# A change to a kernel

A Trainium2 kernel in raw Bass. Each change is traced through the code before it is run; then its result is given, and at the end why.

## The inputs

The reference program's inputs, by name, type and shape:

~~~text
x: float32 [8, 256, 256]
ctx_1024: float32 [8, 256, 256]
L0_xattn_Wq: float32 [256, 256]
L0_xattn_bq: float32 [256]
L0_xattn_Wk: float32 [256, 256]
L0_xattn_bk: float32 [256]
L0_xattn_Wv: float32 [256, 256]
L0_xattn_bv: float32 [256]
L0_xattn_Wo: float32 [256, 256]
L0_xattn_bo: float32 [256]
L0_ffn_router_w1: float32 [256, 128]
L0_ffn_router_w2: float32 [128, 16]
L0_ffn_w1: float32 [16, 256, 512]
L0_ffn_w2: float32 [16, 256, 512]
L0_ffn_w3: float32 [16, 512, 256]
L1_xattn_Wq: float32 [1024, 256]
L1_xattn_bq: float32 [1024]
L1_xattn_Wk: float32 [1024, 256]
L1_xattn_bk: float32 [1024]
L1_xattn_Wv: float32 [1024, 256]
L1_xattn_bv: float32 [1024]
L1_xattn_Wo: float32 [256, 1024]
L1_ffn_router_w: float32 [8, 256]
L1_ffn_w1: float32 [256, 3072]
L1_ffn_w2: float32 [3072, 256]
L2_ffn_ln_gamma: float32 [256]
L2_ffn_ln_beta: float32 [256]
L2_ffn_fc1_q: int32 [256, 1024]
L2_ffn_fc1_scales: float32 [2, 1024]
L2_ffn_fc1_bias: float32 [1024]
L2_ffn_fc2_q: int32 [1024, 256]
L2_ffn_fc2_scales: float32 [8, 256]
L2_ffn_fc2_bias: float32 [256]
L3_xattn_in_proj_weight: float32 [768, 256]
L3_xattn_in_proj_bias: float32 [768]
L3_xattn_out_proj_weight: float32 [256, 256]
L3_xattn_out_proj_bias: float32 [256]
L3_ffn_weight: float32 [256, 256]
L3_ffn_bias: float32 [256]
~~~

## The kernel

This version passes the check below. Parts that the changes do not touch are left out, as marked.

~~~python
from contextlib import ExitStack
import concourse.bass as bass
from concourse import mybir
P = 128
F32 = mybir.dt.float32
F32R = mybir.dt.float32r
I32 = mybir.dt.int32
U32 = mybir.dt.uint32
ALU = mybir.AluOpType
ACT = mybir.ActivationFunctionType
AX = mybir.AxisListType
B, S, D = 8, 256, 256
TILES = B * S // P
KC = D // P
TB = S // P
EPS = 1e-5
BANK = 512
def first(n):
    return isinstance(n, int) and n == 0
def after(engine, sem, n):
    if not (isinstance(n, int) and n <= 0):
        engine.wait_ge(sem, n)
# ... lines 23 to 26 left out
        last = nc.vector.bn_stats(buf.stats[:, j, :], src[:, tile0 + j, :])
# ... lines 28 to 31 left out
        last = nc.vector.bn_aggr(buf.mv[:, j, :], buf.stats[:, j, :])
# ... lines 33 to 35 left out
def norm_rstd(nc, pool, chip, sem, buf, n, count):
    pool.wait_ge(sem["veps"], count + 1)
    nc.gpsimd.tensor_tensor(buf.rstd[:, 0:n], buf.veps[:, 0:n], chip.minus_half[:, 0:n], ALU.pow).then_inc(sem["rstd"], 1)
def norm_apply(nc, dve, src, sem, buf, tile0, n, count, out, sem_out):
    dve.wait_ge(sem["rstd"], count + 1)
    for j in range(n):
        last = nc.vector.tensor_scalar(out[:, j, :], src[:, tile0 + j, :], buf.mv[:, j, 0:1], buf.rstd[:, j:j + 1],
                                       ALU.subtract, ALU.mult)
# ... lines 44 to 58 left out
def norm_buffers(nc, ctx, stage, n):
    buf = Bufs()
    buf.stats = ctx.enter_context(nc.sbuf_tensor(f"{stage}_stats", [P, n, 6], F32))
    buf.mv = ctx.enter_context(nc.sbuf_tensor(f"{stage}_mv", [P, n, 2], F32))
    buf.veps = ctx.enter_context(nc.sbuf_tensor(f"{stage}_veps", [P, n], F32))
    buf.rstd = ctx.enter_context(nc.sbuf_tensor(f"{stage}_rstd", [P, n], F32))
    return buf
def head_attention(nc, chip, stage, w, prefetch):
    H, HD = 16, 64
    SCALE = HD ** -0.5
    E = H * HD
    NCH = E // P
    HPC = P // HD
    NU = NCH * TB
    NB = 2
    NPROB = 4
    NPB = 3
    LAG = 3
    VSTEP = P + HD
    CPR = BANK // S
    NKQ = NCH // CPR
    NV = TB * E // BANK
    STEP = {"hT": 6, ("k", 0): 7, ("q", 0): 8, ("k", 1): 9, ("q", 1): 10, ("k", 2): 11, ("v", 0): 12, ("q", 2): 13, ("v", 1): 14,
            ("k", 3): 15, ("q", 3): NU, ("v", 2): NU + LAG, ("v", 3): NU + LAG + 1}
# ... lines 83 to 94 left out
    def rounds_at(s, b, more, delay=0):
        if first(b):
            own = [name for name in rounds if name in FIRST_STEP and FIRST_STEP[name] + delay == s]
        else:
            own = [name for name in rounds if STEP[name] + delay == NU + s]
        return [(name, b) for name in own] + [(name, b + 1) for name in rounds if more and STEP[name] + delay == s]
    with ExitStack() as ctx:
        def sb(name, shape, dt=F32):
            return ctx.enter_context(nc.sbuf_tensor(f"{stage}_{name}", shape, dt))
        def pb(name, shape):
            return ctx.enter_context(nc.psum_tensor(f"{stage}_{name}", shape, F32))
        nb = norm_buffers(nc, ctx, stage, TB)
        hn = sb("hn", [P, TB, D])
        hT_hi, hT_lo = sb("hT_hi", [P, KC, S], F32R), sb("hT_lo", [P, KC, S], F32R)
        ctxT = sb("ctxT", [P, KC, S])
        ctx_hi, ctx_lo = sb("ctx_hi", [P, KC, S], F32R), sb("ctx_lo", [P, KC, S], F32R)
        k_hi = sb("k_hi", [P, H, S], F32R)
        k_lo = sb("k_lo", [P, H, S], F32R)
        q2 = sb("q2", [P, H, S], F32R)
        vb = sb("vb", [P, TB, (NCH - 1) * HPC * P + HPC * VSTEP])
        prob = sb("prob", [P, NPROB, 2, S])
        probT = sb("probT", [P, 2, KC, 2, S])
        oT = sb("oT", [P, NCH, TB, P])
        nmax = sb("nmax", [P, NPROB, 2])
        rsum = sb("rsum", [P, NPROB, 2])
        rinv = sb("rinv", [P, NPROB, 2])
        ps_score = [pb(f"score{i}", [P, 2, S]) for i in range(NB)]
        ps_T = [pb(f"T{i}", [P, KC, 2, P]) for i in range(2)]
        ps_o = pb("o", [P, S])
# ... lines 124 to 130 stand in the diff
        def projected(f, name):
            r = rounds.index(name)
            return proj[r % NPB], f * PER[r % NPB] + r // NPB + 1
        def consumed(f, name):
            if name == "hT":
                return sem["hT_lo"], f + 1
            what, i = name
            if what == "v":
                return sem["vb"], f * NV + i + 1
            return sem[what + "_lo"], f * NCH + (i + 1) * CPR
        block = ctx.enter_context(nc.Block())
        @block.sync
        def _(sp):
            def context(f):
                if not first(f):
                    sp.wait_ge(sem["ctx_lo"], f)
                for kc in range(KC):
                    sp.dma_start(ctxT[:, kc, :], chip.ctxT_dram[kc * P:(kc + 1) * P, bass.ds(f * S, S)]).then_inc(sem["ctx"], 16)
            tiles = chip.x_rows.rearrange("(t p) d -> p t d", p=P)
            context(0)
            sp.dma_start(chip.x[:, 0:TB, :], tiles[:, 0:TB, :]).then_inc(sem["x"], 16)
            sp.dma_start(chip.x[:, TB:TILES, :], tiles[:, TB:TILES, :]).then_inc(sem["x_rest"], 16)
            context(1)
            n = prefetch.beside(sp, sem["wload"])
            with sp.Fori(2, B) as f:
                context(f)
            sp.wait_ge(sem["vb"], B * NV)
            n += prefetch.behind(sp, sem["wload"])
            sp.wait_ge(sem["wload"], 16 * n)
        @block.tensor
        def _(pe):
            def claim(f, name):
# ... lines 163 to 165 left out
                elif not first(f):
                    last_of_bank = rounds[r::NPB][-1]
                    pe.wait_ge(*consumed(f - 1, last_of_bank))
                    if r == OUT:
                        after(pe, sem["xadd"], f - 1)
                return ps_p[r % NPB]
            def front(f, name):
                if name == "hT":
                    pe.wait_ge(sem["hn"], f + 1)
                else:
                    if first(f) and name[1] == 0:
# ... lines 177 to 188 left out
                elif name[0] == "v":
# ... lines 190 to 193 left out
                                                start=(n == 0), stop=(n == len(passes) - 1))
                else:
                    hi, lo = (ctx_hi, ctx_lo) if name[0] == "k" else (hT_hi, hT_lo)
                    passes = [(wt, x, kc) for wt, x in ((W_hi, hi), (W_hi, lo), (W_lo, hi)) for kc in range(KC)]
                    for o in range(CPR):
                        c = name[1] * CPR + o
                        for n, (wt, x, kc) in enumerate(passes):
                            last = nc.tensor.matmul(ps[:, o * S:(o + 1) * S], wt[:, kc, c * P:(c + 1) * P], x[:, kc, :],
                                                    start=(n == 0), stop=(n == len(passes) - 1))
                last.then_inc(projected(f, name)[0], 1)
            def scores(b, u):
                c, hh, qt = unit(u)
                if qt == 0:
                    pe.wait_ge(sem["k_lo"], b * NCH + c + 1)
                    pe.wait_ge(sem["k_copy"], b * H + hh[1] + 1)
                    pe.wait_ge(sem["q_lo"], b * NCH + c + 1)
                after(pe, sem["prob"], b * NU + u + 1 - NB)
                for i in range(2):
                    q = q2[:, hh[i], qt * P:(qt + 1) * P]
                    nc.tensor.matmul(ps_score[u % NB][:, i, :], q, k_hi[:, hh[i], :], start=True, stop=False)
# ... lines 214 to 222 stand in the diff
            def weighted_values(b, c):
                if c % (NCH // 2) == 0:
                    pe.wait_ge(sem["vb"], b * NV + (1 if c == 0 else 2) * TB)
                pe.wait_ge(sem["probT"], b * NU + TB * (c + 1))
                after(pe, sem["oT"], b * NCH + c)
                for kc in range(KC):
                    for i in range(2):
                        at = (2 * c + i) * P + i * HD
                        last = nc.tensor.matmul(ps_o[i * HD:(i + 1) * HD, :], vb[:, kc, at:at + HD], probT[:, c % 2, kc, i, :],
                                                start=(kc == 0), stop=(kc == KC - 1))
                last.then_inc(sem["pv"], 1)
            def output(b):
                pe.wait_ge(sem["oT"], (b + 1) * NCH)
                held = rounds[OUT::NPB][-1]
                pe.wait_ge(*consumed(b + 1 if not isinstance(b, int) or b < B - 1 else b, held))
                after(pe, sem["xadd"], b)
                for qt in range(TB):
                    for c in range(NCH):
                        last = nc.tensor.matmul(ps_p[OUT][:, qt * D:(qt + 1) * D], oT[:, c, qt, :], w.WoT[:, c, :],
                                                start=(c == 0), stop=(c == NCH - 1))
                last.then_inc(sem["out"], 1)
            def batch(b, more):
                for s in range(NU):
                    scores(b, s)
                    if s >= LAG:
                        transposes(b, s - LAG)
                    elif not first(b):
                        transposes(b - 1, NU + s - LAG)
                    if s == OUT_STEP and not first(b):
                        output(b - 1)
                    if s > LAG and (s - LAG) % TB == 0:
                        weighted_values(b, (s - LAG) // TB - 1)
                    elif s <= LAG and (NU + s - LAG) % TB == 0 and not first(b):
                        weighted_values(b - 1, (NU + s - LAG) // TB - 1)
                    for name, f in rounds_at(s, b, more):
                        front(f, name)
# ... lines 259 to 261 left out
            batch(0, True)
            with pe.Fori(1, B - 1) as b:
                batch(b, True)
            batch(B - 1, False)
            for u in range(NU - LAG, NU + 1):
                if u < NU:
# ... lines 268 to 272 left out
        def _(dve):
            def weights_low(what):
                W, W_hi, W_lo = weights[what]
                dve.wait_ge(sem["w_hi"], SPLIT.index(what) + 1)
                if what == "q":
                    nc.vector.tensor_scalar(w.bq, w.bq, SCALE, None, ALU.mult).then_inc(sem["bq"], 1)
                    nc.vector.scalar_tensor_tensor(W_lo, W, SCALE, W_hi.bitcast(F32), ALU.mult, ALU.subtract).then_inc(sem["w_lo"], 1)
# ... lines 280 to 288 left out
            def low_part(what, f, c):
                if c % CPR == 0:
                    dve.wait_ge(sem[what + "_hi"], f * NCH + c + CPR)
                k, o = rounds.index((what, c // CPR)) % NPB, c % CPR
# ... lines 293 to 298 left out
            def place_v(f, i):
                if first(f) and i == 0:
# ... lines 301 to 303 left out
                for c in range(BANK // P):
                    at = half * BANK + c * P
                    to = at // P * HPC * P
                    last = nc.vector.tensor_tensor(
                        vb[:, j, to:to + HPC * VSTEP].rearrange("p (h s) -> p h s", s=VSTEP)[:, :, 0:HD],
                        ps_p[k][:, c * P:(c + 1) * P].rearrange("p (h d) -> p h d", d=HD),
                        w.bv[:, at:at + P].rearrange("p (h d) -> p h d", d=HD), ALU.add)
                last.then_inc(sem["vb"], 1)
            def read_round(f, name):
                if name == "hT":
                    hT_low(f)
                elif name[0] == "v":
                    place_v(f, name[1])
                else:
                    for c in range(name[1] * CPR, (name[1] + 1) * CPR):
                        low_part(name[0], f, c)
            def largest(b, u):
                dve.wait_ge(sem["score"], b * NU + u + 1)
                nc.vector.tensor_reduce(nmax[:, u % NPROB, :], ps_score[u % NB][:, :, :], AX.X, ALU.max, negate=True).then_inc(sem["nmax"], 1)
            def normalise(b, u):
# ... lines 324 to 332 stand in the diff
                nc.vector.tensor_tensor(xt, xt, ps_p[OUT][:, :].rearrange("p (j d) -> p j d", j=TB), ALU.add).then_inc(sem["xadd"], 1)
            def batch(b, more):
                for s in range(NU):
                    largest(b, s)
                    for name, f in rounds_at(s, b, more, delay=1):
                        read_round(f, name)
                    if s >= 1:
                        normalise(b, s - 1)
                    elif not first(b):
                        normalise(b - 1, NU - 1)
                    if more and s == 0:
                        if first(b):
                            dve.wait_ge(sem["x_rest"], 16)
                        norm_stats(nc, dve, chip.x, sem, nb, (b + 1) * TB, TB, b + 1)
                    if more and s == 2:
                        norm_apply(nc, dve, chip.x, sem, nb, (b + 1) * TB, TB, b + 1, hn, sem["hn"])
                    if s == OUT_STEP + 1 and not first(b):
                        add(b - 1)
                    if more and s == CTX_STEP:
                        context_low(b + 1)
            weights_low("k")
            dve.wait_ge(sem["x"], 16)
            norm_stats(nc, dve, chip.x, sem, nb, 0, TB, 0)
            norm_apply(nc, dve, chip.x, sem, nb, 0, TB, 0, hn, sem["hn"])
# ... lines 357 to 362 left out
            batch(0, True)
            with dve.Fori(1, B - 1) as b:
                batch(b, True)
            batch(B - 1, False)
            normalise(B - 1, NU - 1)
            add(B - 1)
        @block.scalar
        def _(act):
# ... lines 371 to 376 left out
            def context_high(f):
                act.wait_ge(sem["ctx"], 16 * KC * (f + 1))
                if not first(f):
# ... lines 380 to 384 left out
            def high_part(what, f, c):
                act.wait_ge(*projected(f, (what, c // CPR)))
                if what == "q" and first(f) and c == 0:
                    act.wait_ge(sem["bq"], 1)
                k, o = rounds.index((what, c // CPR)) % NPB, c % CPR
# ... lines 390 to 394 left out
            def read_round(f, name):
                if name == "hT":
                    hT_high(f)
                elif name[0] in "kq":
                    for c in range(name[1] * CPR, (name[1] + 1) * CPR):
                        high_part(name[0], f, c)
            def exponentials(b, u):
                act.wait_ge(sem["nmax"], b * NU + u + 1)
                for i in range(2):
                    last = nc.scalar.activation(prob[:, u % NPROB, i, :], ps_score[u % NB][:, i, :], ACT.Exp,
                                                bias=nmax[:, u % NPROB, i:i + 1], accum_out=rsum[:, u % NPROB, i:i + 1])
                last.then_inc(sem["prob"], 1)
            def keep_probT(b, u):
                c, hh, qt = unit(u)
                act.wait_ge(sem["T"], b * NU + u + 1)
                if qt == 0:
                    after(act, sem["pv"], b * NCH + c - 1)
                nc.scalar.copy(probT[:, c % 2, :, :, qt * P:(qt + 1) * P], ps_T[u % 2][:, :, :, :]).then_inc(sem["probT"], 1)
            def keep_output(b, c):
                act.wait_ge(sem["pv"], b * NCH + c + 1)
                nc.scalar.copy(oT[:, c, :, :], ps_o[:, :].rearrange("p (q s) -> p q s", q=TB)).then_inc(sem["oT"], 1)
            def batch(b, more):
                for s in range(NU):
                    for name, f in rounds_at(s, b, more, delay=1):
                        read_round(f, name)
                    if s >= LAG:
                        keep_probT(b, s - LAG)
                    elif not first(b):
                        keep_probT(b - 1, NU + s - LAG)
                    exponentials(b, s)
                    if s > LAG and (s - LAG) % TB == 0:
                        keep_output(b, (s - LAG) // TB - 1)
                    elif s <= LAG and (NU + s - LAG) % TB == 0 and not first(b):
                        keep_output(b - 1, (NU + s - LAG) // TB - 1)
                    if more and s == CTX_STEP:
                        context_high(b + 1)
            weights_high("k")
            context_high(0)
            weights_high("q")
            act.wait_ge(sem["zeros"], 1)
            for h in range(2):
                own, other = rows(h)
                last = nc.scalar.copy(k_lo[other, :, :].rearrange("p (c h) s -> p c h s", h=2)[:, :, h, :],
                                      vb[other, 0, 0:NCH * S].rearrange("p (c s) -> p c s", s=S))
            last.then_inc(sem["zeros"], 1)
            for name in early:
                read_round(0, name)
            weights_high("v")
            batch(0, True)
            with act.Fori(1, B - 1) as b:
                batch(b, True)
            batch(B - 1, False)
            for u in range(NU - LAG, NU + 1):
                if u < NU:
                    keep_probT(B - 1, u)
                if u % TB == 0:
                    keep_output(B - 1, u // TB - 1)
# ... lines 452 to 458 stand in the diff
                        own, other = rows(h)
                        nc.gpsimd.tensor_tensor(k_hi[other, h, :], k_hi[own, h, :].bitcast(F32), k_lo[own, h ^ 1, :].bitcast(F32),
                                                ALU.add).then_inc(sem["k_copy"], 1)
                        pool.wait_ge(sem["k_copy"], f * H + h + 1)
            nc.gpsimd.memset(vb[:, :, :], 0.0).then_inc(sem["zeros"], 1)
            norm_rstd(nc, pool, chip, sem, nb, TB, 0)
# ... lines 465 to 477 stand in the diff
    E = H * HD
    NCH = E // P
    NPAIR = H // 2
    NT = B * NPAIR
    PPU = 4
    NUNIT = NT // PPU
    UPB = NPAIR // PPU
    PPG = 2
    NG = NT // PPG
    GPB = NPAIR // PPG
    RING = 4
    NPT = 4
    NO = 4
    NV = 3
    NPROJ = 3
    LAG = 7
    HALF = 64
    K1, K2 = 3 * HD, 3 * HD + 2
    STRIP = 2 * HD
    STATS, APPLY, CTX = -14, -13, -9
# ... lines 498 to 519 left out
    def rounds_at(s):
        return [(kind, n) for at, o, kind, n in EVENTS if at == s]
# ... lines 522 to 524 left out
    with ExitStack() as ctx:
        def sb(name, shape, dt=F32):
            return ctx.enter_context(nc.sbuf_tensor(f"{stage}_{name}", shape, dt))
        def pb(name, shape):
            return ctx.enter_context(nc.psum_tensor(f"{stage}_{name}", shape, F32))
        nb = norm_buffers(nc, ctx, stage, TB)
# ... lines 531 to 536 left out
        k_hi, k_lo, q_hi, q_lo = (sb(n, [P, NCH, S], F32R) for n in ("k_hi", "k_lo", "q_hi", "q_lo"))
        qa, ka = (sb(n, [P, RING, PPU, S], F32R) for n in ("qa", "ka"))
        vb = sb("vb", [P, NV, TB, H, STRIP])
        probT = sb("probT", [P, NPT, 2, KC, S])
        osb = sb("osb", [P, NO, S])
        on = sb("on", [P, 2, TB, P])
        oT = sb("oT", [P, NCH, TB, P])
        nmax = sb("nmax", [P, 2, TB, 2 * PPU])
        m_hi, m_lo = (sb(n, [2 * PPU, 2, S], F32R) for n in ("m_hi", "m_lo"))
        rinv = sb("rinv", [P, 2, 2 * TB * PPU])
# ... lines 547 to 554 left out
        sem = stage_semaphores(nc, chip, stage,
                               "stats aggr veps rstd hn ones bq W_hi W_lo ctx ctx_hi ctx_lo xbias wload late x_next x_rest "
                               "hTp qp kp vp mTp OTp BTp outp hT_hi hT_lo q_hi q_lo k_hi k_lo vb m_hi m_lo rinv on oT xadd "
                               "score nmax st exp pv osb qrow0 qrow1 qrow2 qrow3 krow0 krow1 krow2 krow3 mrow0 mrow1"
                               + (" l_stats l_aggr l_veps l_rstd l_hn amax qscale iscale v grid unit low big t_ up upp step rows_ "
                                  "XTp linp kept l_xbias l_xadd stored" if linear else ""))
        l_sem = {name: sem["l_" + name] for name in "stats aggr veps rstd hn".split()} if linear else None
        projected = {"hT": "hTp", "q": "qp", "k": "kp", "v": "vp", "mT": "mTp", "OT": "OTp", "BT": "BTp", "out": "outp", "XT": "XTp", "lin": "linp"}
        consumed = {"hT": "hT_lo", "q": "q_lo", "k": "k_lo", "v": "vb", "mT": "m_lo", "OT": "on", "BT": "oT", "out": "xadd", "XT": "kept", "lin": "l_xadd"}
# ... lines 564 to 572 left out
        def _(sp):
# ... lines 574 to 577 left out
            def place(kind, u):
                f, c = divmod(u, UPB)
                hi, lo, to = (q_hi, q_lo, qa) if kind == "q" else (k_hi, k_lo, ka)
# ... lines 581 to 609 left out
        def _(pe):
            def project(kind, n):
# ... lines 612 to 620 left out
                elif kind in "qkv":
# ... lines 622 to 636 left out
                elif kind == "mT":
                    pe.wait_ge(sem["nmax"], 2 * PPU * (n + 1))
                    for qt in range(TB):
                        last = nc.tensor.transpose(ps[0:2 * PPU, qt * P:(qt + 1) * P], nmax[:, n % 2, qt, :], chip.ident[:, :])
                elif kind == "OT":
# ... lines 642 to 646 left out
                elif kind == "BT":
                    pe.wait_ge(sem["on"], n + 1)
                    for qt in range(TB):
                        last = nc.tensor.transpose(ps[:, qt * P:(qt + 1) * P], on[:, n % 2, qt, :], chip.ident[:, :])
                elif kind == "XT":
# ... lines 652 to 655 left out
                elif kind == "lin":
# ... lines 657 to 660 left out
                else:
                    if n == 0 and late:
                        pe.wait_ge(sem["late"], 16 * len(late))
                    pe.wait_ge(sem["oT"], NCH * (n + 1))
                    for qt in range(TB):
                        for c in range(NCH):
                            last = nc.tensor.matmul(ps[:, qt * D:(qt + 1) * D], oT[:, c, qt, :], w.WoT[:, c, :], start=(c == 0), stop=(c == NCH - 1))
                last.then_inc(sem[projected[kind]], 1)
            def scores_and_shifted(T, t, i):
                o = 1 - i
                now, behind = 0 <= T < NT, 0 <= t < NT
                if now:
# ... lines 673 to 676 left out
                    if T > 0:
                        pe.wait_ge(sem["nmax"], 2 * (T - 1) + i + 1)
# ... lines 679 to 693 left out
                if now:
                    last_s.then_inc(sem["score"], 1)
                if behind:
                    last_t.then_inc(sem["st"], 1)
            def weighted_values(n):
                f, g = divmod(n, GPB)
                if g == 0:
                    pe.wait_ge(sem["vb"], f + 1)
                pe.wait_ge(sem["exp"], 2 * PPG * (n + 1))
                after(pe, sem["osb"], n)
                for kc in range(KC):
                    for r in range(2 * PPG):
                        last = nc.tensor.matmul(ps_o[r * STRIP:(r + 1) * STRIP, :], vb[:, f % NV, kc, 4 * g + r, :],
                                                probT[:, (PPG * n + r // 2) % NPT, r % 2, kc, :], start=(kc == 0), stop=(kc == KC - 1))
                last.then_inc(sem["pv"], 1)
            for T in range(FIRST, LAST):
                t = T - LAG
                scores_and_shifted(T, t, 0)
                for this in rounds_at(T):
# ... lines 713 to 717 left out
        def _(dve):
            def weights_low(kind):
                W, hi, lo = weights[kind]
                dve.wait_ge(sem["W_hi"], "kqv".index(kind) + 1)
                if kind == "q":
                    nc.vector.tensor_scalar(w.bq, w.bq, SCALE, None, ALU.mult).then_inc(sem["bq"], 1)
                    nc.vector.scalar_tensor_tensor(lo, W, SCALE, hi[:, :, :].bitcast(F32), ALU.mult, ALU.subtract).then_inc(sem["W_lo"], 1)
# ... lines 725 to 730 left out
            def low_part(kind, f):
                lo, hi, bias = (k_lo, k_hi, w.bk) if kind == "k" else (q_lo, q_hi, w.bq)
# ... lines 733 to 736 left out
                for c in range(NCH):
# ... lines 738 to 745 left out
            def normalise(u):
                dve.wait_ge(sem["OTp"], u + 1)
                heads = bank("OT", u)[:, :].rearrange("p (n s) -> p n s", s=STRIP)
                nc.vector.reciprocal(rinv[:, u % 2, :], heads[:, :, HD]).then_inc(sem["rinv"], 1)
                after(dve, sem["BTp"], u - 1)
                dve.wait_ge(sem["rinv"], u + 1)
                nc.vector.tensor_tensor(on[:, u % 2, :, :].rearrange("p q (h d) -> p (q h) d", d=HD), heads[:, :, 0:HD],
                                        rinv[:, u % 2, :].unsqueeze(2).to_broadcast([P, 2 * TB * PPU, HD]), ALU.mult).then_inc(sem["on"], 1)
            def largest(t, i):
# ... lines 755 to 757 left out
                dve.wait_ge(sem["score"], 2 * t + i + 1)
                nc.vector.tensor_reduce(nmax[:, u % 2, :, i * PPU + j], ps_s[i][:, :, :], AX.X, ALU.max, negate=True).then_inc(sem["nmax"], 1)
            def add(b):
# ... lines 761 to 764 left out
                nc.vector.tensor_tensor(xt, xt, bank("out", b)[:, :].rearrange("p (j d) -> p j d", j=TB), ALU.add).then_inc(sem["xadd"], 1)
            def read_round(kind, n):
                if kind == "hT":
                    hT_low(n)
                elif kind in "qk":
                    low_part(kind, n)
                elif kind == "mT":
                    maxima_low(n)
                elif kind == "OT":
                    normalise(n)
                elif kind == "out":
                    add(n)
                elif kind == "lin":
# ... lines 778 to 783 left out
            def quantise(i, k):
                src = (linear.W if i == 0 else l_hn[:, :, :]).rearrange("p j (n k) -> p j n k", k=BLOCK)
                blocks = lambda ap: ap.rearrange("p (j n) -> p j n", j=TB)
                if k == 0 and i > 0:
                    dve.wait_ge(sem["xadd"], i)
                    norm_stats(nc, dve, chip.x, l_sem, lb, (i - 1) * TB, TB, i - 1)
                elif k == 2 and i == B:
                    dve.wait_ge(sem["v"], i)
                    norm_apply(nc, dve, chip.x, l_sem, lb, (i - 1) * TB, TB, i - 1, l_hn, sem["l_hn"])
                elif k == 3:
                    if i == 0:
                        dve.wait_ge(sem["wload"], 32)
# ... lines 796 to 800 left out
                    nc.vector.tensor_scalar(qscale[:, :], amax[:, :], 1.0 / TOP, TINY, ALU.mult, ALU.max).then_inc(sem["qscale"], 1)
                elif k == 4:
# ... lines 803 to 805 left out
                    nc.vector.tensor_tensor(v[:, :, :].rearrange("p j (n k) -> p j n k", k=BLOCK), src,
                                            blocks(iscale[:, :]).unsqueeze(3).to_broadcast([P, TB, NBLK // TB, BLOCK]), ALU.mult).then_inc(sem["v"], 1)
                elif k == 5:
# ... lines 809 to 812 left out
                    nc.vector.tensor_scalar(grid[:, :, :], grid[:, :, :], 1.0, 1.0 / 8, ALU.max, ALU.mult).then_inc(sem["unit"], 1)
                elif k == 6:
                    dve.wait_ge(sem["unit"], i + 1)
                    nc.vector.scalar_tensor_tensor(low[:, :, :], grid[:, :, :], -0.5, v[:, :, :], ALU.mult, ALU.add).then_inc(sem["low"], 1)
                    dve.wait_ge(sem["low"], i + 1)
                    nc.vector.scalar_tensor_tensor(t_[:, :, :], grid[:, :, :], ROUND, low[:, :, :], ALU.mult, ALU.add).then_inc(sem["big"], 1)
                elif k == 7:
                    dve.wait_ge(sem["big"], i + 1)
                    nc.vector.scalar_tensor_tensor(t_[:, :, :], grid[:, :, :], -ROUND, t_[:, :, :], ALU.mult, ALU.add).then_inc(sem["t_"], 1)
                    dve.wait_ge(sem["t_"], i + 1)
                    nc.vector.tensor_tensor(up[:, :, :], t_[:, :, :], low[:, :, :], ALU.is_lt).then_inc(sem["up"], 1)
                elif k == 8 and i == B:
                    dve.wait_ge(sem["up"], i + 1)
                    nc.vector.tensor_tensor(up[:, :, :], up[:, :, :], grid[:, :, :], ALU.mult).then_inc(sem["upp"], 1)
# ... lines 827 to 830 left out
                    nc.vector.tensor_tensor(rows_[:, :, :].rearrange("p j (n k) -> p j n k", k=BLOCK), t_[:, :, :].rearrange("p j (n k) -> p j n k", k=BLOCK),
                                            blocks(qscale[:, :]).unsqueeze(3).to_broadcast([P, TB, NBLK // TB, BLOCK]), ALU.mult).then_inc(sem["rows_"], 1)
            for T in range(FIRST, LAST + 1):
                if 0 <= T < NT:
                    largest(T, 0)
                for this in rounds_at(T - 1):
# ... lines 837 to 843 left out
                for f in range(B):
                    if T == 8 * f + STATS:
                        if f == 1 and x_rest:
                            dve.wait_ge(sem["x_next"], 16)
                        if f == 2 and x_rest:
                            dve.wait_ge(sem["x_rest"], 16)
                        norm_stats(nc, dve, chip.x, sem, nb, f * TB, TB, f)
                    if T == 8 * f + APPLY:
                        after(dve, sem["hTp"], f)
                        norm_apply(nc, dve, chip.x, sem, nb, f * TB, TB, f, hn, sem["hn"])
# ... lines 854 to 859 left out
        def _(act):
# ... lines 861 to 874 left out
            def high_part(kind, f):
                hi, bias = (k_hi, w.bk) if kind == "k" else (q_hi, w.bq)
# ... lines 877 to 880 left out
                for c in range(NCH):
# ... lines 882 to 885 left out
            def keep_v(f):
# ... lines 887 to 889 left out
                after(act, sem["pv"], GPB * (f - NV + 1))
                nc.scalar.copy(vb[:, f % NV, :, :, 0:HD], bank("v", f)[:, :].rearrange("p (j h d) -> p j h d", j=TB, d=HD)).then_inc(sem["vb"], 1)
# ... lines 892 to 905 left out
            def keep_oT(u):
# ... lines 907 to 911 left out
                nc.scalar.activation(oT[:, c, :, :], bank("BT", u)[:, 0:S].rearrange("p (q s) -> p q s", q=TB), ACT.Identity,
                                     bias=w.bv[:, c:c + 1]).then_inc(sem["oT"], 1)
            def keep_output(n):
                act.wait_ge(sem["pv"], n + 1)
                after(act, sem["OTp"], (n - NO) // 2 + 1)
                nc.scalar.copy(osb[:, n % NO, :], ps_o[:, :]).then_inc(sem["osb"], 1)
            def exponentials(t, i):
                act.wait_ge(sem["st"], 2 * t + (1 - i) + 1)
                after(act, sem["pv"], (t - NPT) // PPG + 1)
                nc.scalar.activation(probT[:, t % NPT, i, :, :], ps_t[i][:, :, :], ACT.Exp).then_inc(sem["exp"], 1)
            def read_round(kind, n):
                if kind == "hT":
                    hT_high(n)
                elif kind in "qk":
                    high_part(kind, n)
                elif kind == "v":
                    keep_v(n)
                elif kind == "mT":
                    maxima_high(n)
                elif kind == "BT":
                    keep_oT(n)
                elif kind == "XT":
# ... lines 934 to 938 left out
            for dst, src in x_rest[:1]:
# ... lines 940 to 942 left out
            for dst, src in x_rest[1:]:
                act.dma_start(dst, src).then_inc(sem["x_rest"], 16)
            for T in range(FIRST, LAST + 1):
# ... lines 946 to 951 left out
                for this in rounds_at(T - 1):
# ... lines 953 to 958 left out
                for kind, n in rounds_at(T - 1):
# ... lines 960 to 965 left out
                for kind, n in rounds_at(T - 1):
                    if kind == "mT":
                        place_maxima(n, 1)
                if T == (STATS if linear else NPAIR):
                    loads = prefetch(act, sem["wload"])
            act.wait_ge(sem["wload"], 16 * loads)
        @block.gpsimd
        def _(pool):
# ... lines 974 to 985 left out
            def linear_norm(n):
                norm_rstd(nc, pool, chip, l_sem, lb, TB, n)
# ... lines 988 to 994 left out
            def linear_bias(n):
                pool.wait_ge(sem["l_hn"], n + 1)
                xt = chip.x[:, n * TB:(n + 1) * TB, :]
                nc.gpsimd.tensor_tensor(xt, xt, linear.bias.unsqueeze(1).to_broadcast([P, TB, D]), ALU.add).then_inc(sem["l_xbias"], 1)
            def scale_rows(i):
                pool.wait_ge(sem["up"], i + 1)
                nc.gpsimd.tensor_tensor(up[:, :, :], up[:, :, :], grid[:, :, :], ALU.mult).then_inc(sem["upp"], 1)
# ... lines 1002 to 1009 left out
            for T in range(FIRST, LAST + 1):
                for f in range(B):
                    if T == 8 * f + STATS:
                        norm_rstd(nc, pool, chip, sem, nb, TB, f)
# ... lines 1014 to 1017 left out
                if T == FIRST:
                    nc.gpsimd.memset(ka[:, :, :, :].bitcast(F32), 1.0).then_inc(sem["ones"], 1)
                    nc.gpsimd.memset(vb[:, :, :, :, :], 1.0).then_inc(sem["ones"], 1)
# ... lines 1021 to 1027 left out
def expert_choice_ffn(nc, chip, stage, w, prefetch):
    E, CAP, FF = 16, 64, 512
    RH = 128
    NF = FF // P
# ... lines 1032 to 1036 left out
    with ExitStack() as ctx:
        def sb(name, shape, dt=F32):
            return ctx.enter_context(nc.sbuf_tensor(f"{stage}_{name}", shape, dt))
        def pb(name, shape):
            return ctx.enter_context(nc.psum_tensor(f"{stage}_{name}", shape, F32))
        nb = norm_buffers(nc, ctx, stage, GT)
# ... lines 1043 to 1045 left out
        prob = sb("prob", [P, S])
        nmax = sb("nmax", [P, 1])
        rsum = sb("rsum", [P, 1])
        rinv = sb("rinv", [P, 1])
# ... lines 1050 to 1072 left out
        sem = stage_semaphores(nc, chip, stage,
                   "stats aggr veps rstd hn hTp hT hidden routerT logit top next nmax exp slotp slot "
                   "saved rows_due gathered0 gathered1 rowsTp rowsT up gate y y_hi y_lo rowsT_lo W_hi W_lo down weighted added wload raw")
# ... lines 1076 to 1082 left out
        def _(sp):
# ... lines 1084 to 1092 left out
            prefetch(sp, sem["wload"])
# ... lines 1094 to 1173 left out
        def _(dve):
            def choose():
# ... lines 1176 to 1181 left out
                nc.vector.tensor_reduce(nmax[:, :], ps_logit[:, 0, :], AX.X, ALU.max, negate=True).then_inc(sem["nmax"], 1)
# ... lines 1183 to 1217 left out
            def products(e, q, more):
                for f in range(NF):
# ... lines 1220 to 1222 left out
                    nc.vector.tensor_tensor(y[:, f % 2, :], gate[:, f % 2, :], ps_value[f % 2][:, :], ALU.mult).then_inc(sem["y"], 1)
# ... lines 1224 to 1246 left out
            with dve.Fori(0, GROUPS) as g:
                norm_stats(nc, dve, chip.x, sem, nb, g * GT, GT, g)
                norm_apply(nc, dve, chip.x, sem, nb, g * GT, GT, g, hn[:, bass.ds(g * GT, GT), :], sem["hn"])
# ... lines 1250 to 1258 left out
        def _(act):
# ... lines 1260 to 1301 left out
            act.wait_ge(sem["nmax"], 1)
            nc.scalar.activation(prob[:, :], ps_logit[:, 0, :], ACT.Exp, bias=nmax[:, :], accum_out=rsum[:, :]).then_inc(sem["exp"], 1)
# ... lines 1304 to 1309 left out
        def _(pool):
# ... lines 1311 to 1337 left out
            with pool.Fori(0, GROUPS) as g:
                norm_rstd(nc, pool, chip, sem, nb, GT, g)
# ... lines 1340 to 1351 left out
def context_attention(nc, chip, stage, prefetch):
    with ExitStack() as ctx:
        def sb(name, shape, dt=F32):
            return ctx.enter_context(nc.sbuf_tensor(f"{stage}_{name}", shape, dt))
        def pb(name, shape):
            return ctx.enter_context(nc.psum_tensor(f"{stage}_{name}", shape, F32))
        nb = norm_buffers(nc, ctx, stage, TB)
# ... lines 1359 to 1362 left out
        prob = sb("prob", [P, TB, S])
        probT = sb("probT", [P, KC, TB, P])
        nmax = sb("nmax", [P, TB])
        rsum = sb("rsum", [P, TB])
        rinv = sb("rinv", [P, TB])
# ... lines 1368 to 1371 left out
        sem = stage_semaphores(nc, chip, stage, "stats aggr veps rstd hn hTp hT score nmax prob T probT rinv out xadd ctxT ctxr wload")
        block = ctx.enter_context(nc.Block())
        @block.sync
        def _(sp):
# ... lines 1376 to 1385 left out
            prefetch(sp, sem["wload"])
        @block.tensor
        def _(pe):
# ... lines 1389 to 1395 left out
            def scores(f):
                pe.wait_ge(sem["ctxT"], 16 * KC * (f + 1))
                pe.wait_ge(sem["hT"], f + 1)
                after(pe, sem["prob"], f)
# ... lines 1400 to 1403 left out
                last.then_inc(sem["score"], 1)
            def transpose_prob(b):
                pe.wait_ge(sem["prob"], b + 1)
                after(pe, sem["probT"], b)
# ... lines 1408 to 1410 left out
                last.then_inc(sem["T"], 1)
            def values(b):
                pe.wait_ge(sem["ctxr"], 16 * (b + 1))
                pe.wait_ge(sem["probT"], b + 1)
                after(pe, sem["xadd"], b)
# ... lines 1416 to 1429 left out
        def _(dve):
            def stats(f):
                norm_stats(nc, dve, chip.x, sem, nb, f * TB, TB, f)
            def norm(f):
                after(dve, sem["hTp"], f)
                norm_apply(nc, dve, chip.x, sem, nb, f * TB, TB, f, hn, sem["hn"])
            def largest(f):
                dve.wait_ge(sem["score"], f + 1)
                nc.vector.tensor_reduce(nmax[:, :], ps_s[:, :, :], AX.X, ALU.max, negate=True).then_inc(sem["nmax"], 1)
            def add(b):
                dve.wait_ge(sem["prob"], b + 1)
                after(dve, sem["xadd"], b)
                nc.vector.reciprocal(rinv[:, :], rsum[:, :]).then_inc(sem["rinv"], 1)
                dve.wait_ge(sem["rinv"], b + 1)
# ... lines 1444 to 1447 left out
                last.then_inc(sem["xadd"], 1)
# ... lines 1449 to 1461 left out
        def _(act):
            def keep_hT(f):
                act.wait_ge(sem["hTp"], f + 1)
                after(act, sem["score"], f)
                nc.scalar.mul(hT[:, :, :], ps_h[:, :, :], float(D) ** -0.5).then_inc(sem["hT"], 1)
            def keep_prob(b):
                act.wait_ge(sem["nmax"], b + 1)
                after(act, sem["T"], b)
                after(act, sem["rinv"], b)
# ... lines 1471 to 1473 left out
                last.then_inc(sem["prob"], 1)
            def keep_probT(b):
                act.wait_ge(sem["T"], b + 1)
                nc.scalar.copy(probT[:, :, :, :], ps_T[:, :, :, :]).then_inc(sem["probT"], 1)
# ... lines 1478 to 1485 left out
        def _(pool):
            chip.sems.clear_last_stage(nc)
            with pool.Fori(0, B) as f:
                norm_rstd(nc, pool, chip, sem, nb, TB, f)
GT = 4
GN = GT * P
GROUPS = TILES // GT
def quantised_ffn(nc, chip, stage, w, prefetch):
    F = 1024
    NF = F // P
    with ExitStack() as ctx:
        def sb(name, shape, dt=F32):
            return ctx.enter_context(nc.sbuf_tensor(f"{stage}_{name}", shape, dt))
        def pb(name, shape):
            return ctx.enter_context(nc.psum_tensor(f"{stage}_{name}", shape, F32))
        na = norm_buffers(nc, ctx, stage + "a", GT)
        nb = norm_buffers(nc, ctx, stage + "b", GT)
# ... lines 1503 to 1515 left out
        sa = stage_semaphores(nc, chip, stage + "a", "stats aggr veps rstd h")
        sem = stage_semaphores(nc, chip, stage, "stats aggr veps rstd hn hTp hT hT_hi hT_lo dequant W_hi W_lo half_b2 up y y_hi y_lo down hb xres xadd wload")
# ... lines 1518 to 1521 left out
        def _(sp):
            prefetch(sp, sem["wload"])
        @block.tensor
        def _(pe):
# ... lines 1526 to 1541 left out
            def down(g):
                for t in range(GT):
                    if t % 2 == 0:
                        after(pe, sem["xadd"], g * 2 + t // 2 - 1)
# ... lines 1546 to 1566 left out
        def _(dve):
# ... lines 1568 to 1577 left out
            def norm_x(g):
# ... lines 1579 to 1581 left out
                norm_stats(nc, dve, h, sem, nb, 0, GT, g)
            def norm_h(g):
                after(dve, sem["hTp"], g * KC)
                norm_apply(nc, dve, h, sem, nb, 0, GT, g, hn, sem["hn"])
            def add(g):
                dve.wait_ge(sem["xres"], g + 1)
                for i in range(2):
                    dve.wait_ge(sem["down"], g * 2 + i + 1)
                    xt = chip.x[:, bass.ds(g * GT + 2 * i, 2), :]
                    nc.vector.scalar_tensor_tensor(xt, ps_z[i][:, :, :], 0.5, xt, ALU.mult, ALU.add).then_inc(sem["xadd"], 1)
            nc.vector.tensor_scalar(half_b2[:, :], w.b2, 0.5, None, ALU.mult).then_inc(sem["half_b2"], 1)
# ... lines 1593 to 1602 left out
            nc.vector.scalar_tensor_tensor(W[0][:, :, :], w.q1, -128.0, w.s1, ALU.add, ALU.mult).then_inc(sem["dequant"], 1)
# ... lines 1604 to 1606 left out
            nc.vector.scalar_tensor_tensor(W[1][:, :, :], w.q2, -128.0, w.s2, ALU.add, ALU.mult).then_inc(sem["dequant"], 1)
# ... lines 1608 to 1643 left out
        def _(pool):
            chip.sems.clear_last_stage(nc)
            pool.wait_ge(sem["half_b2"], 1)
            with pool.Fori(0, GROUPS) as g:
                norm_rstd(nc, pool, chip, sa, na, GT, g)
                norm_rstd(nc, pool, chip, sem, nb, GT, g)
                pool.wait_ge(sem["hn"], g + 1)
                nc.gpsimd.tensor_tensor(h[:, :, :], h[:, :, :], half_b2[:, :].unsqueeze(1).to_broadcast([P, GT, D]), ALU.add).then_inc(sem["hb"], 1)
# ... lines 1652 to 1654 left out
def top2_experts(nc, chip, stage, w):
    WIDTHS = [256] * 4 + [512] * 4
    E = len(WIDTHS)
    NF = [n // P for n in WIDTHS]
    F0 = [sum(NF[:e]) for e in range(E)]
    NCH = sum(NF)
    NU = 4
    with ExitStack() as ctx:
        def sb(name, shape, dt=F32):
            return ctx.enter_context(nc.sbuf_tensor(f"{stage}_{name}", shape, dt))
        def pb(name, shape):
            return ctx.enter_context(nc.psum_tensor(f"{stage}_{name}", shape, F32))
        nb = norm_buffers(nc, ctx, stage, GT)
# ... lines 1668 to 1673 left out
        score = sb("score", [P, GT, E])
# ... lines 1675 to 1688 left out
        sem = stage_semaphores(nc, chip, stage, "stats aggr veps rstd hn hTp hT zeros router route scoreT scorep score top weight up relu y y_hi y_lo W_hi W_lo hT_lo down xadd")
# ... lines 1690 to 1697 left out
        def _(pe):
            def transpose_h(g):
                pe.wait_ge(sem["hn"], g + 1)
                for kc in range(KC):
                    after(pe, (sem["scoreT"], sem["score"])[kc], g)
# ... lines 1703 to 1718 left out
            def up(g, e):
                if first(g):
                    pe.wait_ge(sem["W_lo"], e + 1)
                for c in range(F0[e], F0[e] + NF[e]):
                    after(pe, sem["relu"], g * NCH + c + 1 - NU)
# ... lines 1724 to 1728 left out
            def down(g, e):
                for t in range(GT):
                    if t % 2 == 0:
                        after(pe, sem["xadd"], (g * E + e) * 2 + t // 2 - 1)
                    for f in range(NF[e]):
                        if t == 0:
                            pe.wait_ge(sem["y_lo"], g * NCH + F0[e] + f + 1)
# ... lines 1736 to 1761 left out
        def _(dve):
            def norm(g):
                norm_stats(nc, dve, chip.x, sem, nb, g * GT, GT, g)
                after(dve, sem["hTp"], g * KC)
                norm_apply(nc, dve, chip.x, sem, nb, g * GT, GT, g, hn, sem["hn"])
            def choose(g, place):
# ... lines 1768 to 1775 left out
                if place == 0:
                    dve.wait_ge(sem["scorep"], g + 1)
                    nc.vector.tensor_copy(score[:, :, :], ps_h[1][:, :].rearrange("p (j e) -> p j e", j=GT)[:, :, 0:E]).then_inc(sem["score"], 1)
                    dve.wait_ge(sem["score"], g + 1)
# ... lines 1780 to 1797 left out
                nc.vector.tensor_tensor(key[:, :, :], onehot[1][:, :, :], spread(share[1][:, :]), ALU.mult).then_inc(sem["weight"], 1)
# ... lines 1799 to 1810 left out
            def low(g, e, c):
                dve.wait_ge(sem["y_hi"], g * NCH + c + 1)
                nc.vector.tensor_tensor(y_lo[:, e % 2, c - F0[e], :], y[:, c % NU, :], y_hi[:, e % 2, c - F0[e], :].bitcast(F32),
                                        ALU.subtract).then_inc(sem["y_lo"], 1)
            def square(g, e):
                if first(g) and e + 1 < E:
                    split_weights(e + 1)
                for c in range(F0[e], F0[e] + NF[e]):
                    dve.wait_ge(sem["relu"], g * NCH + c + 1)
                    nc.vector.tensor_tensor(y[:, c % NU, :], relu[:, c % NU, :], relu[:, c % NU, :], ALU.mult).then_inc(sem["y"], 1)
# ... lines 1821 to 1823 left out
            def add(g, e):
                for i in range(2):
# ... lines 1826 to 1829 left out
                    last.then_inc(sem["xadd"], 1)
# ... lines 1831 to 1856 left out
        def _(act):
            def front(g):
                for kc in range(KC):
                    act.wait_ge(sem["hTp"], g * KC + kc + 1)
                    after(act, sem["up"], g * NCH)
# ... lines 1862 to 1869 left out
            def high(g, e, c):
                act.wait_ge(sem["y"], g * NCH + c + 1)
                nc.scalar.copy(y_hi[:, e % 2, c - F0[e], :], y[:, c % NU, :]).then_inc(sem["y_hi"], 1)
            def rectify(g, e):
# ... lines 1874 to 1877 left out
                for c in range(F0[e], F0[e] + NF[e]):
                    act.wait_ge(sem["up"], g * NCH + c + 1)
                    after(act, sem["y_lo"], g * NCH + c + 1 - NU)
                    nc.scalar.activation(relu[:, c % NU, :], ps_u[c % NU][:, :], ACT.Relu).then_inc(sem["relu"], 1)
# ... lines 1882 to 1900 left out
        def _(pool):
            chip.sems.clear_last_stage(nc)
            nc.gpsimd.memset(scoreT[:, :], 0.0).then_inc(sem["zeros"], 1)
            with pool.Fori(0, GROUPS) as g:
                norm_rstd(nc, pool, chip, sem, nb, GT, g)
class Weights:
    pass
def load_heads(a, prefix, E, at, parts, high=None):
# ... lines 1909 to 1914 left out
    at = at[:, 3 * KC * E + n * D:]
# ... lines 1916 to 1930 left out
    def fetch(sp, sem, late=True):
# ... lines 1932 to 1962 left out
    at = at[:, 4 * words:]
# ... lines 1964 to 1972 left out
def load_top2(a, at, parts, high):
    w = Weights()
    NF = a["L1_W1"].shape[1] // P
# ... lines 1976 to 1983 left out
    at = at[:, KC * NF * P + NF * D:]
# ... lines 1985 to 2005 left out
def build(nc, a, out):
    with ExitStack() as ctx:
        def sb(name, shape, dt=F32):
            return ctx.enter_context(nc.sbuf_tensor(name, shape, dt))
# ... lines 2010 to 2012 left out
        chip = Chip()
        chip.sems = SemaphoreReuse()
        chip.x = sb("x_tok", [P, TILES, D])
        chip.ctxT_dram, chip.ctx_dram = a["ctxT"], a["ctx"]
        chip.experts_dram = a["L0_experts"]
        chip.x_rows = nc.dram_tensor("x_rows", (B * S, D), F32).ap()
        chip.h_rows = nc.dram_tensor("h_rows", (B * S, D), F32).ap()
        chip.ident = sb("ident", [P, P])
        chip.minus_half = sb("minus_half", [P, TILES])
# ... lines 2022 to 2104 left out
~~~

## The check

Each version is built for the chip and then run in the instruction-level simulator with its race detector on. The run must end, and the outputs must be finite and agree with the reference within bounds. A version can fail by a data race, a semaphore race, a deadlock, NaN or inf, wrong values, a read of memory that it has not written, or a refusal by the build. The simulator fills memory that was never written with NaN and refuses most reads of bytes that still belong to an earlier tile.

## Change 1, to the kernel above

~~~diff
--- before.py
+++ after.py
@@ -124,7 +124,7 @@
         ps_p = [pb(f"proj{i}", [P, BANK]) for i in range(NPB)]
         sem = stage_semaphores(nc, chip, stage,
                    "stats aggr veps rstd hn zeros proj0 proj1 proj2 out w_hi w_lo bq ctx ctx_hi ctx_lo hT_hi hT_lo k_hi k_copy k_lo "
-                   "q_hi q_lo vb score nmax prob rinv probn T probT pv oT xadd wload x x_rest")
+                   "q_hi q_lo vb score nmax prob rinv probn probn_pool T probT pv oT xadd wload x x_rest")
         weights = {"k": (w.WkT, w.Wk_hi, w.Wk_lo), "q": (w.WqT, w.Wq_hi, w.Wq_lo), "v": (w.WvT, w.Wv_hi, w.Wv_lo)}
         SPLIT = "kqv"
         proj = (sem["proj0"], sem["proj1"], sem["proj2"])
@@ -214,9 +214,9 @@
                     last = nc.tensor.matmul(ps_score[u % NB][:, i, :], q, k_lo[:, hh[i], :], start=False, stop=True)
                 last.then_inc(sem["score"], 1)
             def transposes(b, u):
-                pe.wait_ge(sem["probn"], b * NU + u + 1)
                 after(pe, sem["probT"], b * NU + u - 1)
                 for i in range(2):
+                    pe.wait_ge(sem[("probn", "probn_pool")[i]], b * NU + u + 1)
                     for kc in range(KC):
                         last = nc.tensor.transpose(ps_T[u % 2][:, kc, i, :], prob[:, u % NPROB, i, kc * P:(kc + 1) * P], chip.ident[:, :])
                 last.then_inc(sem["T"], 1)
@@ -324,9 +324,7 @@
                 dve.wait_ge(sem["prob"], b * NU + u + 1)
                 nc.vector.reciprocal(rinv[:, u % NPROB, :], rsum[:, u % NPROB, :]).then_inc(sem["rinv"], 1)
                 dve.wait_ge(sem["rinv"], b * NU + u + 1)
-                for i in range(2):
-                    last = nc.vector.tensor_scalar(prob[:, u % NPROB, i, :], prob[:, u % NPROB, i, :], rinv[:, u % NPROB, i:i + 1], None, ALU.mult)
-                last.then_inc(sem["probn"], 1)
+                nc.vector.tensor_scalar(prob[:, u % NPROB, 0, :], prob[:, u % NPROB, 0, :], rinv[:, u % NPROB, 0:1], None, ALU.mult).then_inc(sem["probn"], 1)
             def add(b):
                 dve.wait_ge(sem["out"], b + 1)
                 xt = chip.x[:, bass.ds(b * TB, TB), :]
@@ -452,7 +450,11 @@
         @block.gpsimd
         def _(pool):
             chip.sems.clear_last_stage(nc)
-            def copy_k(f, chunks=range(NCH)):
+            def normalise(b, u):
+                pool.wait_ge(sem["rinv"], b * NU + u + 1)
+                nc.gpsimd.tensor_tensor(prob[:, u % NPROB, 1, :], prob[:, u % NPROB, 1, :],
+                                        rinv[:, u % NPROB, 1:2].to_broadcast([P, S]), ALU.mult).then_inc(sem["probn_pool"], 1)
+            def copy_k(f, chunks):
                 for c in chunks:
                     pool.wait_ge(sem["k_hi"], f * NCH + c + 1)
                     for h in (2 * c, 2 * c + 1):
@@ -465,13 +467,23 @@
             pool.wait_ge(sem["zeros"], 2)
             pool.wait_ge(sem["rstd"], 1)
             copy_k(0, range(CPR))
-            norm_rstd(nc, pool, chip, sem, nb, TB, 1)
-            pool.wait_ge(sem["rstd"], 2)
-            copy_k(0, range(CPR, NCH))
-            copy_k(1)
-            with pool.Fori(2, B) as b:
-                norm_rstd(nc, pool, chip, sem, nb, TB, b)
-                copy_k(b)
+            def batch(b, more):
+                for s in range(NU):
+                    if s >= 1:
+                        normalise(b, s - 1)
+                    elif not first(b):
+                        normalise(b - 1, NU - 1)
+                    if more and s == 1:
+                        norm_rstd(nc, pool, chip, sem, nb, TB, b + 1)
+                        pool.wait_ge(sem["rstd"], b + 2)
+                    for name, f in rounds_at(s, b, more, delay=1):
+                        if name[0] == "k":
+                            copy_k(f, range(name[1] * CPR, (name[1] + 1) * CPR))
+            batch(0, True)
+            with pool.Fori(1, B - 1) as b:
+                batch(b, True)
+            batch(B - 1, False)
+            normalise(B - 1, NU - 1)
 def narrow_head_attention(nc, chip, stage, w, prefetch, late=(), x_rest=(), linear=None, out=None):
     H, HD = 16, 16
     SCALE = HD ** -0.5
~~~

### Trace

1. Hunks in order.
- Hunk 1 adds the semaphore `probn_pool`.
- Hunk 2: PE `transposes` waits on `probn` before i=0 and on `probn_pool` before i=1; touches `prob`, `ps_T[u % 2]`.
- Hunk 3: DVE `normalise` scales only `prob[:, u % NPROB, 0, :]`; `probn` still rises once a unit.
- Hunk 4: new pool `normalise` reads `rinv[..., 1:2]`, rewrites `prob[..., 1, :]`, raises `probn_pool`; `copy_k` loses its default argument.
- Hunk 5: the pool schedule becomes a `batch` loop with `normalise`, `norm_rstd` and `copy_k` by round.

2. Constants: E=1024, NCH=8, TB=2, NU=16, CPR=2, NKQ=4, NPROB=4, NB=2, LAG=3. STEP of k rounds: 7, 9, 11, 15.

3. Operands. `prob` and `rinv` are fp32 SBUF on 128 partitions, so the pool touches no PSUM. The broadcast is along the free dim, [P,1] to [P,256], and each Q7 core reads only its own partitions. Both calls of `copy_k` pass `chunks`. The allocator `stage_semaphores` is left out, so room for one more name cannot be counted.

4. Counts of `probn_pool`. batch(0) runs s=1..15, normalise(0,0..14): 15. Each later batch adds (b-1,15) and (b,0..14): 16. The tail adds (7,15): total 128. The increment for global unit n=16b+u brings the value to n+1, which is the PE's wait `b * NU + u + 1`. Only the pool increments it, in unit order.

5. Are the pool's reads ordered after their writers? It waits `rinv >= n+1`. That increment sits on the DVE reciprocal, which follows `dve.wait_ge(sem["prob"], b * NU + u + 1)`. So ACT's exponentials of n and `rinv` slot n%4 are complete. DVE writes half 0 and the pool half 1 of the slot: disjoint bytes.

6. Can ACT overwrite `prob` slot n%4 (unit n+4) early? At step s ACT runs `keep_probT(b, s - LAG)` before `exponentials(b, s)`. For s=n+4 it waits `T >= n+2`, and T reached n+1 on the last transpose of n, issued after `probn_pool >= n+1`. At s=4, b=0: keep_probT(0,1) waits T>=2, covering unit 0. At b=3, s=1 (unit 49): keep_probT(2,14) waits T>=47, covering unit 45. The slot is free in time.

7. Can DVE overwrite `rinv` slot n%4 before the pool has read it? The reciprocal of n+4 waits `prob >= n+5`, raised by exponentials of n+4, which step 6 places after `probn_pool >= n+1`. The chain is pool, `probn_pool`, PE, `T`, ACT, `prob`, DVE; it closes the write-after-read.

8. Removed PE wait: the single `probn` wait moved below `after(pe, sem["probT"], ...)` and still precedes the i=0 transposes. `ps_T` keeps its guard.

9. `norm_rstd` and `rstd` counts. One call before the loop gives 1. At s==1 of batch b=0..6, count=b+1: it waits `veps >= b+2`, raised by DVE's `norm_stats` at s==0 of batch b, and brings `rstd` to b+2. The pool waits b+2, and DVE's `norm_apply` at s==2 waits `count + 1` = b+2. Total 8, as before. The `rstd` buffer is rewritten only after `veps >= b+2`, which DVE raises after its earlier `norm_apply`, with many waited DVE instructions between. Cycle? The pool at s=1 needs DVE's normalise(b,0) at s=1 and stats at s=0; both come before DVE's s=2 wait.

10. Does `copy_k` cover every chunk once, in order? With delay=1, b≥1: own rounds need STEP+1 = 16+s; ("k",3) gives 16, so s=0. Rounds of b+1: k0 at s=8, k1 at 10, k2 at 12; k3 would need s=16, outside the range, and arrives as own at the next batch's s=0. Frame order is chunks 0-1, 2-3, 4-5, 6-7, so `k_copy` reaches `f * H + h + 1` as waited. batch(7) runs only (k3,7) at s=0.

11. Frame 0. `copy_k(0, range(CPR))` covers k0; k1..k3 come from FIRST_STEP, which is left out (lines 83 to 94), as is `early`. ACT reads `early` rounds before its batch and the rest through the same `rounds_at(..., delay=1)`. The passing pool code ran k0, then `norm_rstd(..., 1)` needing DVE's batch(0) s=0, then chunks 2..7. The printed lines do not show which k rounds FIRST_STEP holds.

12. Deadlock through the pool's order? `copy_k` at step s waits `k_hi`, raised by ACT's `read_round` at its step s, after the PE's `front` at step s-1. The PE up to step s-1 needs `probn_pool` up to unit s-4, which the pool gave at step s-3. Take (k3,b) at s=0: the pool first runs normalise(b-1,15), needing exponentials(b-1,15) at ACT's step 15 and scores at PE step 15, which need only earlier pool work. The PE's front of k3 ends step 15.
PE waits on `k_copy`, assuming c=u//2 as `weighted_values` implies: scores(b,0) needs heads 0,1 of frame b, copied at step 8 of b-1. Chunks 6,7 are needed at u=12,14, copied at s=0. Each wait points backwards in step.

13. Does the pool's `normalise(b, s-1)` block a `copy_k` the PE needs first? It needs scores of s-1 and, since DVE runs `largest(b, s)` before its own `normalise(b, s-1)`, scores of s. A round copied at step s must be needed by scores at a step above s. Round i is first needed at u=4i. DVE's `low_part` has the same placement: at step s it follows `largest(b, s)`, which needs scores s, and the PE waits `k_lo` at the same point. In the passing code the round therefore sits at a step below 4i, which also frees the pool in frame 0.

14. `k_hi[other, h, :]` write-after-read against the previous frame's scores. The pool's write follows `k_hi >= f * NCH + c + 1` from ACT as before; the change only delays it. k0 of b+1 at s=8 is chunks 0-1 (units 0..3), k1 at 10 units 4..7, k2 at 12 units 8..11; the pool's normalise(b, s-1) just before already implies those scores ended. k3 at s=0 follows unit 15.

15. Pool neighbours. The Trainium skill, GPSIMD Engine Reference, states that consecutive Pool instructions are no barrier between cores. `copy_k` crosses partitions and waits `k_copy` after each instruction. `normalise` shares no bytes with `copy_k` or `norm_rstd`, and consecutive calls use different slots. The same slot returns at n+4, behind the `rinv` chain of step 7. The removed `rstd >= 2` wait reappears at s==1.

16. Semaphore race? `rinv` gains a second waiter but has one incrementer. The last `probn_pool` increment (128) is waited by the PE's tail transposes, with u<NU running to 15; their lines are left out.

17. Weighing. Counts agree, every new access has a semaphore chain, and no cycle appears. The riskiest new access is the pool's read of `rinv` against DVE's rewrite four units later, closed by `pe.wait_ge(sem[("probn", "probn_pool")[i]], ...)` with `act.wait_ge(sem["T"], ...)`. What remains open is the unprinted FIRST_STEP and the semaphore allocator. The forecast is a pass.

Verdict before the run: it passes the check (chance of passing: 77 in 100).

### Result

The version failed with a data race.

~~~text
RaceCondition: Serialization hazard (Pool instruction with Q7 core 4 writing SBUF partitions 64-79 then Pool instruction with Q7 core 0 writing SBUF partitions 64-79): the earlier instruction is Pool instruction #217 and engine Pool is only synchronized with Pool instructions through #216 when the current instruction issues; two Q7 cores both reading, or both writing, the same 16 SBUF partitions at the same time can corrupt data and hang the Pool engine (seen on trn2 hardware). Make the Pool engine wait for the earlier instruction's completion before it issues the current one.
Earlier instruction:
I-8309 :  PL TensorTensor wait:S[a2_rinv]>=2 out=[dt.float32@a2_prob_set+768:[[2048, 128], [1, 256]]] in=[dt.float32@a2_prob_set+768:[[2048, 128], [1, 256]], dt.float32@a2_rinv_set+3:[[8, 128], [0, 256]]] op=AluOpType.mult  update:S[a2_probn_pool]++1
Current instruction:
I-8311 :  PL TensorTensor wait:S[a2_k_hi]>=5 out=[dt.float32r@a2_k_hi_set+264192:[[4096, 64], [1, 256]]] in=[dt.float32@a2_k_hi_set+2048:[[4096, 64], [1, 256]], dt.float32@a2_k_lo_set+2304:[[4096, 64], [1, 256]]] op=AluOpType.add  update:S[a2_k_copy]++1
~~~

## Trying a fix

The message pairs two neighbouring Pool instructions. The earlier, `a2_rinv` >= 2, is `normalise(0, 1)`: it starts at partition 0, so core 4 writes partitions 64-79. The current one, `k_hi` >= 5, is `copy_k` chunk 4, head 8: output offset 264192 is 64 * 4096 + 2048, so it starts at partition 64 and core 0 writes 64-79. Disjoint bytes, as in step 15, do not separate two cores sharing 16 partitions. Hunk 5 put `normalise` before `copy_k` with only a `k_hi` wait between, which does not cover instruction #217. A repair must await `probn_pool` before any `copy_k`. Waiting inside `normalise` covers every call, including the s == 0 one before ("k", 3). The reverse order already waits on `k_copy`, and `norm_rstd` waits on `rstd`.

~~~diff
--- before.py
+++ after.py
@@ -455,4 +455,5 @@
                 nc.gpsimd.tensor_tensor(prob[:, u % NPROB, 1, :], prob[:, u % NPROB, 1, :],
                                         rinv[:, u % NPROB, 1:2].to_broadcast([P, S]), ALU.mult).then_inc(sem["probn_pool"], 1)
+                pool.wait_ge(sem["probn_pool"], b * NU + u + 1)
             def copy_k(f, chunks):
                 for c in chunks:
~~~

After unit b * NU + u the only incrementer brings `probn_pool` to b * NU + u + 1, so Pool waits for its own finished instruction and no other engine joins the wait. Every `copy_k` then starts after the preceding `normalise` has completed. No space or new semaphore is needed. The remaining risk is the unprinted `FIRST_STEP`: if ("k", 1) is early, its frame 0 copy is missing and a deadlock would show. The first caller's narrow range makes that unlikely. Chance of passing: 83 in 100.

The patched version passed the check.

The patched version passes; it was not run on a chip. It cures the fault and keeps the split of `prob`. It also adds more order than needed: Pool waits after each unit, even where another `normalise` follows, and gives up that overlap. "must await `probn_pool` before any `copy_k`" is too wide: none precedes `copy_k(0, range(CPR))`. The forecast's view of `FIRST_STEP` was a guess; no deadlock appeared. The printed lines show no other place to mend.

## Why change 1 failed

By the message, two Pool instructions in flight together must not have different Q7 cores both reading, or both writing, the same 16 partitions; it reports corruption and hangs on trn2 hardware, and a chip was not run. Before the change, waits on `zeros` and `rstd` preceded the `copy_k` calls of frame 0. From frame 2, `norm_rstd` was ordered through `hn`, the PE and `k_hi`. Each copy waited on `k_copy`.

The trace in hindsight. Step 15 went wrong: "`normalise` shares no bytes with `copy_k` or `norm_rstd`". That is true of the bytes but does not settle the order. The step noted that `copy_k` crosses partitions, then tested only byte overlap and the wait after each copy, assuming nothing was needed before one. The printed code gave a hint: in frame 0 the passing pool code waited for its own work with `pool.wait_ge(sem["rstd"], 1)` and `pool.wait_ge(sem["rstd"], 2)` before `copy_k`, with no shared bytes to protect. Step 15 saw the second wait reappear at s==1 without asking its purpose.

Step 14 holds through the `rinv` wait in `normalise`, not through its completion. Step 17 ranked the `rinv` read as riskiest; that chain was sound and is unchanged in the patched version. Its "every new access has a semaphore chain" repeats the fault of step 15.

To carry over. When Pool compute instructions become neighbours, count the Q7 cores from the start partition of each operand. If different cores would both read, or both write, the same 16 partitions, check that the earlier instruction's completion is ordered before the later one issues, even where the bytes are disjoint. A wait by the pool on its own semaphore in passing code may mark such a boundary.
